# Shared-expert units split into half steps, and part of batch 2's second-FFN routing moved from the attention tail into the attention rounds

A Trainium2 kernel in Tile, reviewed for correctness before it was run.

## The reference

~~~python
import numpy as np
import jax
import jax.numpy as jnp
def _softmax(x, axis=-1):
    return jax.nn.softmax(x, axis=axis)
def _gelu(x):
    return jax.nn.gelu(x, approximate=True)
def _silu(x):
    return jax.nn.silu(x)
def _sigmoid(x):
    return jax.nn.sigmoid(x)
def _layernorm(x, axis=-1, eps=1e-05):
    m = jnp.mean(x, axis=axis, keepdims=True)
    v = jnp.var(x, axis=axis, keepdims=True)
    return (x - m) / jnp.sqrt(v + eps)
def _scatter_add(tgt, idx, src, axis=0):
    return tgt.at[idx].add(src)
def _segment_sum(src, seg, n):
    return jax.ops.segment_sum(src, seg, n)
kernel_name = 'mk_macaron_d1_jaxref_r8_2745a8'
def setup_inputs(seed: int=0):
    np.random.seed(seed)
    _w = jnp.asarray
    def _L0_attn_setup():
        import jax, jax.numpy as jnp
        import numpy as np
        import math
        HIDDEN = 256
        NUM_HEADS = 16
        HEAD_SIZE = HIDDEN // NUM_HEADS
        BATCH = 2
        SEQ = 256
        key = jax.random.key(seed)
        k_x, k_wq, k_bq, k_wo, k_bo = jax.random.split(key, 5)
        scale_in = 1.0 / math.sqrt(HIDDEN)
        return {'x': jax.random.normal(k_x, (BATCH, SEQ, HIDDEN), dtype=jnp.float32), 'Wqkv': jax.random.normal(k_wq, (HIDDEN, 3 * HIDDEN), dtype=jnp.float32) * scale_in, 'bqkv': jax.random.normal(k_bq, (3 * HIDDEN,), dtype=jnp.float32) * 0.01, 'Wo': jax.random.normal(k_wo, (HIDDEN, HIDDEN), dtype=jnp.float32) * scale_in, 'bo': jax.random.normal(k_bo, (HIDDEN,), dtype=jnp.float32) * 0.01}
    _L0_attn_in = _L0_attn_setup()
    def _L0_ffn_setup():
        import jax, jax.numpy as jnp
        import numpy as np
        HIDDEN = 256
        N_EXPERTS = 8
        N_SHARED = 2
        TOP_K = 2
        MOE_FF = 176
        SHARED_FF = N_SHARED * MOE_FF
        SCALE = 2.5
        BATCH, SEQ = (2, 128)
        key = jax.random.key(seed)
        ks = jax.random.split(key, 8)
        s = 0.02
        return {'hidden_states': jax.random.normal(ks[0], (BATCH, SEQ, HIDDEN), jnp.float32), 'gate_w': jax.random.normal(ks[1], (N_EXPERTS, HIDDEN), jnp.float32) * s, 'shared_wg': jax.random.normal(ks[2], (SHARED_FF, HIDDEN), jnp.float32) * s, 'shared_wu': jax.random.normal(ks[3], (SHARED_FF, HIDDEN), jnp.float32) * s, 'shared_wd': jax.random.normal(ks[4], (HIDDEN, SHARED_FF), jnp.float32) * s, 'exp_wg': jax.random.normal(ks[5], (N_EXPERTS, MOE_FF, HIDDEN), jnp.float32) * s, 'exp_wu': jax.random.normal(ks[6], (N_EXPERTS, MOE_FF, HIDDEN), jnp.float32) * s, 'exp_wd': jax.random.normal(ks[7], (N_EXPERTS, HIDDEN, MOE_FF), jnp.float32) * s}
    _L0_ffn_in = _L0_ffn_setup()
    _d = {'L0_attn_x': _L0_attn_in['x'], 'L0_attn_Wqkv': _L0_attn_in['Wqkv'], 'L0_attn_bqkv': _L0_attn_in['bqkv'], 'L0_attn_Wo': _L0_attn_in['Wo'], 'L0_attn_bo': _L0_attn_in['bo'], 'L0_ffn_gate_w': _L0_ffn_in['gate_w'], 'L0_ffn_shared_wg': _L0_ffn_in['shared_wg'], 'L0_ffn_shared_wu': _L0_ffn_in['shared_wu'], 'L0_ffn_shared_wd': _L0_ffn_in['shared_wd'], 'L0_ffn_exp_wg': _L0_ffn_in['exp_wg'], 'L0_ffn_exp_wu': _L0_ffn_in['exp_wu'], 'L0_ffn_exp_wd': _L0_ffn_in['exp_wd']}
    _x0 = _d['L0_attn_x']
    _d['L0_attn_x'] = jax.random.normal(jax.random.fold_in(jax.random.key(seed), 1), (4, 512, 256), dtype=_x0.dtype)
    del _x0
    return _d
def reference(L0_attn_x, L0_attn_Wqkv, L0_attn_bqkv, L0_attn_Wo, L0_attn_bo, L0_ffn_gate_w, L0_ffn_shared_wg, L0_ffn_shared_wu, L0_ffn_shared_wd, L0_ffn_exp_wg, L0_ffn_exp_wu, L0_ffn_exp_wd):
    def _L0_attn_ref(x, Wqkv, bqkv, Wo, bo):
        import jax, jax.numpy as jnp
        import numpy as np
        import math
        HIDDEN = 256
        NUM_HEADS = 16
        HEAD_SIZE = HIDDEN // NUM_HEADS
        BATCH = 2
        SEQ = 256
        b, s, _ = x.shape
        kqv = x @ Wqkv + bqkv
        kqv = kqv.reshape(b, s, 3, NUM_HEADS, HEAD_SIZE)
        q = kqv[:, :, 0]
        k = kqv[:, :, 1]
        v = kqv[:, :, 2]
        scores = jnp.einsum('bsnh,btnh->bnst', k, q) / math.sqrt(HEAD_SIZE)
        ones = jnp.ones_like(scores)
        scores = jnp.triu(scores) + -10000.0 * jnp.tril(ones, k=-1)
        attn = jax.nn.softmax(scores, axis=2)
        out = jnp.einsum('bnkq,bknh->bqnh', attn, v)
        out = out.reshape(b, s, NUM_HEADS * HEAD_SIZE)
        return out @ Wo + bo
    def _L0_ffn_ref(hidden_states, gate_w, shared_wg, shared_wu, shared_wd, exp_wg, exp_wu, exp_wd):
        import jax, jax.numpy as jnp
        import numpy as np
        HIDDEN = 256
        N_EXPERTS = 8
        N_SHARED = 2
        TOP_K = 2
        MOE_FF = 176
        SHARED_FF = N_SHARED * MOE_FF
        SCALE = 2.5
        BATCH, SEQ = (2, 128)
        B, S, D = hidden_states.shape
        T = B * S
        xf = hidden_states.reshape(T, D)
        scores = jax.nn.sigmoid(xf @ gate_w.T)
        topk_w, topk_idx = jax.lax.top_k(scores, TOP_K)
        topk_w = topk_w / (topk_w.sum(axis=-1, keepdims=True) + 1e-20)
        topk_w = topk_w * SCALE
        shared_out = jax.nn.silu(xf @ shared_wg.T) * (xf @ shared_wu.T) @ shared_wd.T
        h = jax.nn.silu(jnp.einsum('td,efd->etf', xf, exp_wg)) * jnp.einsum('td,efd->etf', xf, exp_wu)
        all_out = jnp.einsum('etf,edf->etd', h, exp_wd)
        picked = all_out[topk_idx, jnp.arange(T)[:, None]]
        routed_out = (topk_w[..., None] * picked).sum(axis=1)
        return (shared_out + routed_out).reshape(B, S, D)
    x = L0_attn_x
    x = x + 0.5 * _L0_ffn_ref(_layernorm(x, axis=-1), L0_ffn_gate_w, L0_ffn_shared_wg, L0_ffn_shared_wu, L0_ffn_shared_wd, L0_ffn_exp_wg, L0_ffn_exp_wu, L0_ffn_exp_wd)
    x = x + _L0_attn_ref(_layernorm(x, axis=-1), L0_attn_Wqkv, L0_attn_bqkv, L0_attn_Wo, L0_attn_bo)
    x = x + 0.5 * _L0_ffn_ref(_layernorm(x, axis=-1), L0_ffn_gate_w, L0_ffn_shared_wg, L0_ffn_shared_wu, L0_ffn_shared_wd, L0_ffn_exp_wg, L0_ffn_exp_wu, L0_ffn_exp_wd)
    return x
_drawn_inputs = setup_inputs
def setup_inputs(seed=0):
    import zlib
    import numpy as np
    out = dict(_drawn_inputs(seed))
    spreads = {}
    factors = {'L0_attn_bqkv': 4.878,
     'L0_attn_bo': 5.872,
     'L0_ffn_gate_w': 8.569,
     'L0_ffn_shared_wg': 2.893,
     'L0_ffn_shared_wu': 2.862,
     'L0_ffn_shared_wd': 2.857,
     'L0_ffn_exp_wg': 2.721,
     'L0_ffn_exp_wu': 2.692,
     'L0_ffn_exp_wd': 2.679}
    for name, (base, spread) in spreads.items():
        noise = np.random.default_rng([zlib.crc32(name.encode()), seed]).standard_normal(out[name].shape)
        drawn = base * np.exp(spread * noise) if base else spread * noise
        out[name] = jnp.asarray(drawn.astype(out[name].dtype))
    for name, factor in factors.items():
        out[name] = (out[name] * factor).astype(out[name].dtype)
    return out
~~~

## The kernel before

This version passed the check below.

Parts that the change does not touch are left out, as marked.

~~~python
from contextlib import ExitStack
import concourse.bass as bass
import concourse.tile as tile
from concourse import mybir
from concourse.masks import make_causal_mask, make_identity, make_lower_triangular
from concourse._compat import with_exitstack
F32 = mybir.dt.float32
I32 = mybir.dt.int32
U32 = mybir.dt.uint32
PE = mybir.EngineType.PE
SP = mybir.EngineType.SP
AF = mybir.ActivationFunctionType
ALU = mybir.AluOpType
AX = mybir.AxisListType
PSUM = bass.MemoryType.PSUM
DRAM = bass.MemoryType.DRAM
P = 128
B = 4
S = 512
D = 256
NT = S // P
KD = D // P
H = 16
HD = 16
NG = 4
NH = 2
E = 8
FE = 176
FS = 352
NC = 3
G2 = 2 * FE
FR = FE - P
HP = P // 2
T = B * S
W = D + 16
ROWS = T + P
PADROW = E * ROWS
GROUPS = [range(B), range(B - 1), range(B - 1, B)]
FIRST, MOST, LAST = range(3)
NBS = [len(bs) * S * 2 // P + E - 1 for bs in GROUPS]
NB = max(NBS)
EPS = 1e-5
SCALE = 2.5
MASKED = -10000.0
DROP = -1e30
BIG = 3e38
# ... lines 47 to 49 left out
def macaron(ctx: ExitStack, tc: tile.TileContext, x_in, wqkv_in, bqkv_in, wo_in, bo_in, gate_in,
            swg_in, swu_in, swd_in, egu_in, ewd_in, out):
    nc = tc.nc
    const = ctx.enter_context(tc.tile_pool(name="const", bufs=1))
    work = ctx.enter_context(tc.tile_pool(name="work", bufs=2))
    dram = ctx.enter_context(tc.tile_pool(name="dram", bufs=1, space=DRAM))
    ps = ctx.enter_context(tc.tile_pool(name="ps", bufs=2, space=PSUM))
    ctx.enter_context(tc.manual_schedule())
    def bank(name, tag, bufs=3):
        return ps.tile([P, S], F32, tag=tag, name=name, bufs=bufs)
    def dense(name):
        return bank(name, "dense", 2)
    xs = [const.tile([P, NT, D], F32, name=f"x{b}") for b in range(B)]
    def load_x(b, eng):
        eng.dma_start(out=xs[b], in_=x_in[b].rearrange("(n p) d -> p n d", p=P))
    gw = const.tile([P, KD, E], F32, name="gw")
    wsg = const.tile([P, KD, FS], F32, name="wsg")
    wsu = const.tile([P, KD, FS], F32, name="wsu")
    wsd = const.tile([P, NC, D], F32, name="wsd")
    wgu = const.tile([P, KD, E * G2], F32, name="wgu")
    wd = const.tile([P, 2, E * D], F32, name="wd")
    wqkv = const.tile([P, KD, 3 * D], F32, name="wqkv")
    wo = const.tile([P, KD, D], F32, name="wo")
    bv = const.tile([P, D], F32, name="bv")
    bo = const.tile([P, D], F32, name="bo")
    bqk = const.tile([P, 2, NH], F32, name="bqk")
# ... lines 76 to 95 left out
    ident = const.tile([P, P], F32, name="ident")
    make_identity(nc, ident)
    power = const.tile([P, NT], F32, name="power")
    nc.vector.memset(power, -0.5)
    desc = const.tile([P, E], F32, name="desc")
    for e in range(E):
        nc.vector.memset(desc[:, e:e + 1], float(E - e))
    triangle = const.tile([P, S], F32, name="triangle")
    nc.gpsimd.memset(triangle, 0.0)
    make_causal_mask(nc, triangle[:, S - P:S], mask_val=DROP)
    later = const.tile([P, P], F32, name="later")
    make_lower_triangular(nc, later, val=1.0, diag=False)
    ones = const.tile([P, P], F32, name="ones")
    nc.gpsimd.memset(ones, 1.0)
    nfloor = const.tile([P, NT], F32, name="nfloor")
# ... lines 111 to 115 left out
    def numbers(pool, name, pattern, base=0, channel=0):
        t = pool.tile([P] + [n for _, n in pattern], F32, name=name)
# ... lines 118 to 125 left out
    blank = const.tile([P, W], F32, name="blank")
# ... lines 127 to 130 left out
    ticked = const.tile([1, 1], F32, name="ticked")
    warm = const.tile([P, 1], F32, name="warm")
    nc.scalar.activation(warm, ones[:, 0:1], AF.Exp)
    dispatched, returned = {}, {}
    for g in range(len(GROUPS)):
        dispatched[g] = dram.tile([PADROW + P, W], F32, name=f"dispatched{g}")
        returned[g] = dram.tile([2 * T, D], F32, name=f"returned{g}")
    va = const.tile([P, NT, H, 32], F32, name="va")
    spread = [const.tile([P, NT, 4, 32], F32, name=f"spread{v}") for v in range(2)]
    own = const.tile([P, 2], F32, name="own")
    extra = const.tile([P, 2], F32, name="extra")
    qscale = const.tile([P, 2], F32, name="qscale")
    qbias = const.tile([P, 2, NH], F32, name="qbias")
    kbias = const.tile([P, 2, NH], F32, name="kbias")
# ... lines 145 to 162 left out
    def measure(b, tiles=range(NT)):
        if tiles[0] == 0:
            stats[b] = work.tile([P, NT, 2], F32, tag="mv", name="mv", bufs=4)
        for t in tiles:
            st = work.tile([P, 6], F32, tag="st", name="st", bufs=4)
            nc.vector.bn_stats(st, xs[b][:, t, :])
            nc.vector.bn_aggr(stats[b][:, t, :], st)
    def root(b):
        rs = work.tile([P, NT], F32, tag="rs", name="rs", bufs=4)
        nc.gpsimd.tensor_scalar(rs, stats[b][:, :, 1], EPS, None, ALU.add)
        nc.gpsimd.tensor_tensor(rs, rs, power, ALU.pow)
        roots[b] = rs
    def offset(b):
        shift = work.tile([P, NT], F32, tag="nmr", name="nmr", bufs=4)
        nc.vector.scalar_tensor_tensor(shift, stats[b][:, :, 0], -1.0, roots[b], ALU.mult, ALU.mult)
        shifts[b] = shift
    def scale(b, tiles=range(NT), pool=None):
        if tiles[0] == 0:
            normed[b] = (pool or work).tile([P, NT, W], F32, tag="xn", name="xn", bufs=4 if pool else 2)
        for t in tiles:
            nc.scalar.activation(
                normed[b][:, t, 0:D], xs[b][:, t, :], AF.Identity,
                bias=shifts[b][:, t:t + 1], scale=roots[b][:, t:t + 1],
            )
    def transposed(src, k, dst):
# ... lines 188 to 194 left out
    SYNC = mybir.DependencyInfo(mybir.DependencyClass.Sync, mybir.DependencyReason.DATA)
    def apart(group, members, ins):
        tc.declare_no_dep(ins, group=group, reason="distinct rows")
        tc.add_to_no_dep_group(group, ins)
        members.append(ins)
    def tick():
        nc.gpsimd.memset(ticked, 0.0)
    def after(ins, others):
        for o in others:
            tc.add_manual_dep(ins, o.name, SYNC, reason="rows written through indices")
    def small(tag, shape=(P, NT, E), pool=None):
        if pool:
            return pool.tile(list(shape), F32, tag=f"{tag}w", name=tag)
        return work.tile(list(shape), F32, tag=tag, name=tag)
    def over(v, n):
        return v.unsqueeze(2).to_broadcast([P, n, E])
    def logits(bs, b, half):
        if b == bs[0] and half == 0:
            pl = dense("pl")[:, 0:len(bs) * NT * E]
            tops[bs] = {"pl": pl.rearrange("p (t e) -> p t e", e=E)}
        pl = tops[bs]["pl"]
        for t in (2 * half, 2 * half + 1):
            for k in range(KD):
                nc.tensor.matmul(
# ... lines 219 to 221 left out
                )
    def sigmoid(bs, i, pool=None):
        r = tops[bs]
        if i == 0:
            r["sc"] = small("r_sc", (P, len(bs) * NT, E), pool)
            nc.vector.tensor_scalar(r["sc"], r["pl"], -80.0, None, ALU.max)
            nc.scalar.activation(r["sc"], r["sc"], AF.Exp, scale=-1.0)
        else:
            nc.vector.tensor_scalar(r["sc"], r["sc"], 1.0, None, ALU.add)
            nc.vector.reciprocal(r["sc"], r["sc"])
    def top(bs, n, pool=None):
        r, nt = tops[bs], len(bs) * NT
        if n == 0:
            r["best"] = small("r_best", (P, 2, nt), pool)
            r["hot"] = small("r_hot", (P, 2, nt, E), pool)
            src = r["sc"]
        else:
            src = small("r_rest", (P, nt, E), pool)
            nc.vector.scalar_tensor_tensor(src, r["hot"][:, 0], -4.0, r["sc"], ALU.mult, ALU.add)
# ... lines 241 to 257 left out
    def count(group, b):
        bs = GROUPS[group]
        if b == bs[0]:
            counts[group] = const.tile([P, len(bs) * NT + 1, E], F32, name=f"counts{group}")
            nc.vector.memset(counts[group][:, 0], 0.0)
        cum = counts[group]
        for t in range(NT):
            n = (b - bs[0]) * NT + t
            nc.vector.tensor_tensor(cum[:, n + 1], cum[:, n], tops[b]["both"][:, t], ALU.add)
    def label(b):
        xn = normed[b]
        nc.gpsimd.memset(xn[:, :, D + 2:W], 0.0)
        nc.gpsimd.tensor_copy(xn[:, :, D], token[:, NT * b:NT * (b + 1)])
        nc.gpsimd.tensor_copy(xn[:, :, D + 1], tops[b]["first"])
    def rank(group, b):
        r = tops[b]
# ... lines 274 to 276 left out
        both = r["both"]
        nc.tensor.matmul(pp, lhsT=later, rhs=both.rearrange("p t e -> p (t e)"), start=True, stop=False)
        nc.tensor.matmul(pp, lhsT=ones, rhs=cum.rearrange("p t e -> p (t e)"), start=False, stop=True)
        row = small("r_row")
        nc.vector.tensor_tensor(row, pp.rearrange("p (t e) -> p t e", e=E), first_row, ALU.add)
# ... lines 282 to 285 left out
        at = r["at"] = work.tile([P, 2, NT], U32, tag="r_at", name="r_at")
        nc.vector.tensor_copy(at, dest)
    def gate(group, b):
# ... lines 289 to 293 left out
        g = work.tile([P, 2, NT], F32, tag="gate", name="gate", bufs=B + 1)
# ... lines 295 to 297 left out
        gates[group, b] = g
    def send(group, b, i):
        t, n = i // 2, i % 2
        at = tops[b]["at"]
        tick()
        apart(f"moved{group}", moves[group], nc.gpsimd.indirect_dma_start(
            out=dispatched[group][:], out_offset=bass.IndirectOffsetOnAxis(ap=at[:, n, t:t + 1], axis=0),
            in_=normed[b][:, t, :], in_offset=None,
        ).ins)
    def value(ap, engine, top):
        return nc.values_load(
            ap, engines=[engine], min_val=0, max_val=top,
            skip_runtime_bounds_check_because="the table is made from counts that add up to the tokens",
        )
    tables = {}
    def plan(group, pool=None):
        nb, tiles = NBS[group], len(GROUPS[group]) * NT
        spare, used = None if pool else work.tile([P, S], F32, tag="h", name="spare", bufs=NC + 1), [0]
        def small(name, shape, dt=F32, keep=False):
            if pool or keep:
                return (pool or work).tile(list(shape), dt, tag=f"p_{name}{group}", name=f"p_{name}", bufs=1)
            n = shape[1] * (shape[2] if len(shape) > 2 else 1)
            lo, used[0] = used[0], used[0] + n
            t = spare[:, lo:lo + n]
            return t.rearrange("p (a b) -> p a b", b=shape[2]) if len(shape) > 2 else t
        total = dense("total")[:, 0:E]
        nc.tensor.matmul(total, lhsT=ones, rhs=counts[group][:, tiles], start=True, stop=True)
        apart(f"moved{group}", moves[group], nc.sync.dma_start(
            out=dispatched[group][PADROW:PADROW + P, :], in_=blank
        ).ins)
        pads = small("pads", (P, E), I32, True)
        nc.vector.tensor_tensor(pads, total, first_row[:, 0], ALU.add)
        for e in range(E):
# ... lines 331 to 353 left out
        nc.vector.scalar_tensor_tensor(row, ex, float(ROWS), row, ALU.mult, ALU.add)
        rows_i = small("rows", (P, nb), I32, True)
        nc.vector.tensor_scalar(rows_i, row, float(PADROW), None, ALU.min)
        gu_i = small("gu", (P, nb), I32, True)
        nc.vector.tensor_scalar(gu_i, ex, E - 1.0, float(G2), ALU.min, ALU.mult)
        d_i = small("d", (P, nb), I32, True)
        nc.vector.tensor_scalar(d_i, ex, E - 1.0, float(D), ALU.min, ALU.mult)
        number = small("number", (P, nb), keep=True)
        nc.vector.tensor_scalar(number, ex, -1.0, float(E), ALU.mult, ALU.add)
        tables[group] = rows_i, gu_i, d_i, number
    def experts(fp, groups, beside):
        pairs = [(g, list(range(j, min(j + 2, NBS[g])))) for g in groups for j in range(0, NBS[g], 2)]
        AHEAD = 3
        xbs, wrs, ids, xTs, hTs = {}, {}, {}, {}, {}
        hbs = [fp.tile([P, 3, P], F32, name=f"hb{i}") for i in range(2)]
        for hb in hbs:
            nc.vector.memset(hb[:, 1], 0.0)
        def load(p):
            g, js = pairs[p]
            xb = fp.tile([P, 2, W], F32, tag="xb", name="xb", bufs=5)
# ... lines 374 to 378 left out
            if len(js) > 1:
                wr = wrs[p] = fp.tile([P, D], F32, tag="wr", name="wr", bufs=AHEAD + 4)
                o = value(tables[g][2][0:1, js[1]:js[1] + 1], SP, (E - 1) * D)
                nc.sync.dma_start(out=wr[HP:HP + FR], in_=ewd_in[P:FE, bass.ds(o, D)])
        def turn_rows(p):
            g, js = pairs[p]
            xb, n, j = xbs.pop(p), len(js), js[0]
            pt = bank("xt", "b").rearrange("p (i k q) -> p i k q", i=2, k=KD)
            for i in range(n):
                for k in range(KD):
                    nc.tensor.transpose(pt[:, i, k], xb[:, i, k * P:(k + 1) * P], ident)
            xT = fp.tile([P, 2, KD, P], F32, tag="xT", name="xT", bufs=2)
            nc.scalar.copy(xT[:, 0:n], pt[:, 0:n])
            xTs[p] = xT
            second = fp.tile([P, 2], F32, tag="second", name="second", bufs=3)
# ... lines 394 to 396 left out
            to = fp.tile([P, 2], U32, tag="to", name="to", bufs=6)
# ... lines 398 to 401 left out
        def gate_up(p):
            g, js = pairs[p]
            xT, n = xTs.pop(p), len(js)
            a = fp.tile([P, 2, FE], F32, tag="ab", name="ab", bufs=2)
            hb = hbs[p % 2]
            gus = []
            for i, j in enumerate(js):
                gu = bank("gu", "a")
                gus.append(gu)
                o = value(tables[g][1][0:1, j:j + 1], PE, (E - 1) * G2)
                for k in range(KD):
# ... lines 413 to 418 left out
            for i, gu in enumerate(gus):
                for c, lo, hi in ((2 * i, 0, P), (1, P, FE)):
                    at = i * HP if c == 1 else 0
                    nc.vector.tensor_tensor(
                        hb[:, c, at:at + hi - lo], a[:, i, lo:hi], gu[:, FE + lo:FE + hi], ALU.mult
                    )
        def turn_hidden(p):
# ... lines 426 to 429 left out
            hT = fp.tile([P, 3, P], F32, tag="hT", name="hT", bufs=2)
            nc.vector.tensor_copy(hT[:, 0:n + 1], pt[:, 0:n + 1])
            hTs[p] = hT
        def down(p):
            g, js = pairs[p]
            hT, n, to = hTs.pop(p), len(js), ids.pop(p)
            pys = [bank("yb", "b")[:, 0:D] for _ in js]
            os = [value(tables[g][2][0:1, j:j + 1], PE, (E - 1) * D) for j in js]
            for i, o in enumerate(os):
                nc.tensor.matmul(pys[i], lhsT=hT[:, 2 * i], rhs=wd[:, 0, bass.ds(o, D)], start=True, stop=False)
            rests = [wd[0:FR, 1, bass.ds(os[0], D)]]
            if n > 1:
                rests.append(wrs.pop(p)[HP:HP + FR])
            for i, rest in enumerate(rests):
                r = slice(i * HP, i * HP + FR)
                nc.tensor.matmul(pys[i], lhsT=hT[r, 1], rhs=rest, start=False, stop=True)
            y = fp.tile([P, 2, D], F32, tag="yb", name="yb", bufs=3)
            for i in range(n):
                (nc.vector.tensor_copy if i else nc.scalar.copy)(y[:, i], pys[i])
                tick()
                apart(f"back{g}", backs[g], nc.gpsimd.indirect_dma_start(
                    out=returned[g][:], out_offset=bass.IndirectOffsetOnAxis(ap=to[:, i:i + 1], axis=0),
                    in_=y[:, i], in_offset=None, bounds_check=2 * T - 1, oob_is_err=False,
                ).ins)
        N = len(pairs)
# ... lines 455 to 465 left out
    def fetch(group, b, pool=None, both=False):
        ys = fetched[group, b] = (pool or work).tile(
            [P, 2, NT, D], F32, tag="ys", name="ys", bufs=B if pool else 1
        )
        for q in range(NT // 2):
            for n in range(2):
                lo = n * T + b * S + 2 * q * P
                ins = (nc.scalar if both and n else nc.sync).dma_start(
                    out=ys[:, n, 2 * q:2 * q + 2],
                    in_=returned[group][lo:lo + 2 * P, :].rearrange("(t p) d -> p t d", p=P),
# ... lines 476 to 481 left out
                ALU.mult, ALU.add,
            )
    def weighted(group, b, i):
        t, n = i // 2, i % 2
        y = fetched[group, b][:, n, t]
        nc.scalar.mul(y, y, gates[group, b][:, n, t:t + 1])
    def joined(group, b, i):
        t, n = i // 2, i % 2
        nc.gpsimd.tensor_tensor(xs[b][:, t], xs[b][:, t], fetched[group, b][:, n, t], ALU.add)
    def store(b, q):
        nc.sync.dma_start(
            out=out[b, 2 * q * P:(2 * q + 2) * P, :].rearrange("(n p) d -> p n d", p=P),
            in_=xs[b][:, 2 * q:2 * q + 2],
        )
    hs, pending, waiting = {}, [], []
    UNITS = NC + 2
    def shared(b, i, silu):
        xnT = rowsT[b]
        if i < NC:
            c, m = i, rows_of(i)
            gs = []
            for w in (wsg, wsu):
                gs.append(bank("gs", "a"))
                for k in range(KD):
                    nc.tensor.matmul(
                        gs[-1][:m], lhsT=w[:, k, c * P:c * P + m], rhs=xnT[:, k, :],
                        start=(k == 0), stop=(k == KD - 1),
                    )
            def gated():
                h = hs[b, c] = work.tile([P, S], F32, tag="h", name="h", bufs=NC + 1)
                if silu:
                    nc.scalar.activation(h[:m], gs[0][:m], AF.Silu)
                else:
                    nc.scalar.activation(h[:m], gs[0][:m], AF.Tanh, scale=0.5)
                    nc.vector.scalar_tensor_tensor(h[:m], h[:m], 1.0, gs[0][:m], ALU.add, ALU.mult)
                nc.vector.scalar_tensor_tensor(
                    h[:m], h[:m], 1.0 if silu else 0.5, gs[1][:m], ALU.mult, ALU.mult
                )
            return gated
        q = i - NC
        po = dense("po").rearrange("p (i d) -> p i d", d=D)
        for i in range(2):
            t = 2 * q + i
            for c in range(NC):
                m = rows_of(c)
                nc.tensor.matmul(
                    po[:, i, :], lhsT=hs[b, c][:m, t * P:(t + 1) * P], rhs=wsd[:m, c, :],
                    start=(c == 0), stop=(c == NC - 1),
                )
        def added():
            xv = xs[b][:, 2 * q:2 * q + 2, :]
            nc.vector.scalar_tensor_tensor(xv, po, 0.5, xv, ALU.mult, ALU.add)
        return added
    def flush():
        while pending:
            pending.pop(0)()
    def fill(silu=True, lag=1):
        flush()
        pending.append(shared(*waiting.pop(0), silu))
        if not lag:
            flush()
    def wait_with(*bs):
        todo = [[(b, i) for i in range(UNITS)] for b in bs]
        waiting.extend(todo[0][:NC])
        for n, units in enumerate(todo):
            if n + 1 < len(todo):
                waiting.append(todo[n + 1][0])
            waiting.extend(units[NC:])
            if n + 1 < len(todo):
                waiting.extend(todo[n + 1][1:NC])
    LEAD = 10
    PER = 2 * NT
    TILES = [0, 3, 2, 1]
    def attention(ap, beside):
        xnTs, qs, ks, mxs, oTs, prs, os = {}, {}, {}, {}, {}, {}, {}
        pqs, pvs, pys = {}, {}, {}
        wes, sums, ats, aTs, avs = {}, {}, {}, {}, {}
        def turn_in(b, k):
            if k == 0:
                xnTs[b] = work.tile([P, KD, S], F32, tag="xnT", name="xnT")
            transposed(normed[b], k, xnTs[b])
        def project(b, half, s, k):
            if k == 0:
                pqs[b] = dense("pq")
            pq, c0 = pqs[b], s * D + half * P
            nc.tensor.matmul(
                pq, lhsT=wqkv[:, k, c0:c0 + P], rhs=xnTs[b][:, k, :], start=(k == 0), stop=(k == KD - 1)
            )
            if k < KD - 1:
                return
            name = ("qT", "kT")[s]
            to = ap.tile([P, 2, S], F32, tag=name, name=name, bufs=3)
            for v in range(2):
                if s == 0:
                    bias, scale = qbias[:, v, half:half + 1], qscale[:, v:v + 1]
                else:
                    bias, scale = kbias[:, v, half:half + 1], own[:, v:v + 1]
                nc.scalar.activation(to[:, v], pq, AF.Identity, bias=bias, scale=scale)
            (qs, ks)[s][b, half] = to
        def values(b, i, n):
            if n == 0:
# ... lines 583 to 595 left out
        def behind(b):
            bh = ap.tile([P, 2, H, 1 + HD], F32, tag="behind", name="behind")
            live = va[:, :, :, 0:1 + HD]
            nc.gpsimd.tensor_tensor(bh[:, 1], live[:, 2], live[:, 3], ALU.add)
            nc.gpsimd.tensor_tensor(bh[:, 0], live[:, 1], bh[:, 1], ALU.add)
            sums[b] = [bh[:, 0], bh[:, 1], live[:, 3]]
        def bias(b, q):
            xv = xs[b][:, 2 * q:2 * q + 2]
            nc.gpsimd.tensor_tensor(xv, xv, bo.unsqueeze(1).to_broadcast([P, 2, D]), ALU.add)
        def rows(r):
            return slice(32 * r, 32 * r + 32)
        def max_pair(w, pair):
            b, g, t = w // 16, w // 4 % 4, TILES[w % 4]
            half, v, n = g // 2, g % 2, (t + 1) * P
            if w % 16 == 0 and pair == 0:
                mxs[b] = ap.tile([P, NT, H], F32, tag="mx", name="mx", bufs=2)
            h = 4 * g + 2 * pair
            scs = []
            for i in range(2):
                r = rows(2 * pair + i)
                scs.append(bank("sm", "a")[:, :n])
                nc.tensor.matmul(
                    scs[i], lhsT=qs[b, half][r, v, t * P:n], rhs=ks[b, half][r, v, 0:n],
                    start=True, stop=True,
                )
            for i, sc in enumerate(scs):
# ... lines 622 to 638 left out
        def exp_pair(w, pair):
            b, g, c = w // 16, w // 4 % 4, w % 4
            half, v, n = g // 2, g % 2, S - c * P
            if w not in prs:
                prs[w] = ap.tile([P, 4, n], F32, tag=f"pr{c}", name=f"pr{c}", bufs=2 if c < 1 else 1)
            pr = prs[w]
            for i in (2 * pair, 2 * pair + 1):
                sc = bank("se", "b")
                nc.tensor.matmul(
                    sc[:, :n], lhsT=ks[b, half][rows(i), v, c * P:(c + 1) * P],
                    rhs=qs[b, half][rows(i), v, c * P:S], start=True, stop=True,
                )
                nc.scalar.activation(pr[:, i], sc[:, :n], AF.Exp)
            dg = pr[:, 2 * pair:2 * pair + 2, 0:P]
            nc.gpsimd.affine_select(
                out=dg, in_=dg, compare_op=ALU.is_ge, fill=0.0,
                base=0, pattern=[[0, 2], [1, P]], channel_multiplier=-1,
            )
        def weigh(j, c):
# ... lines 658 to 660 left out
            av = avs[j]
            pr = prs.pop(4 * j + c)
            for r in range(4):
                nc.tensor.matmul(
# ... lines 665 to 667 left out
            if c == NT - 1:
                if g == 0:
                    oTs[b] = ap.tile([P, NG, S], F32, tag="oT", name="oT")
                nc.scalar.copy(oTs[b][:, g, :], av)
        def masked_weight(b):
            we = ap.tile([P, NT, H], F32, tag="we", name="we", bufs=1)
# ... lines 674 to 677 left out
            nc.scalar.activation(we, we, AF.Exp)
            wes[b] = we
            os[b] = ap.tile([P, NT, H, 1 + HD], F32, tag="o", name="o")
        def masked(b, t):
            pw = dense("pw")[:, 0:H * (1 + HD)].rearrange("p (h d) -> p h d", d=1 + HD)
            nc.tensor.matmul(pw, lhsT=later, rhs=va[:, t, :, 0:1 + HD], start=True, stop=(t == NT - 1))
            if t < NT - 1:
                nc.tensor.matmul(pw, lhsT=ones, rhs=sums[b][t], start=False, stop=True)
            nc.vector.tensor_tensor(
                os[b][:, t], pw, wes[b][:, t].unsqueeze(2).to_broadcast([P, H, 1 + HD]), ALU.mult
            )
        def normalize(b, t):
            if t == 0:
                ats[b] = ap.tile([P, NT, D], F32, tag="at", name="at")
            pa = dense("pa")
            for g in range(NG):
                nc.tensor.transpose(pa[:, g * P:(g + 1) * P], oTs[b][:, g, t * P:(t + 1) * P], ident)
            o = os[b][:, t]
            nc.vector.tensor_tensor(o, o, pa.rearrange("p (h d) -> p h d", d=32)[:, :, 0:1 + HD], ALU.add)
            rc = ap.tile([P, H], F32, tag="rc", name="rc", bufs=2)
            nc.vector.reciprocal(rc, o[:, :, 0])
            nc.gpsimd.tensor_tensor(
                ats[b][:, t].rearrange("p (h d) -> p h d", d=HD), o[:, :, 1:1 + HD],
                rc.unsqueeze(2).to_broadcast([P, H, HD]), ALU.mult,
            )
        def turn(b, k):
            if k == 0:
                aTs[b] = work.tile([P, KD, S], F32, tag="fT", name="aT")
            transposed(ats[b], k, aTs[b])
        def output(b, i, n):
            if n == 0:
                pys[b] = dense("py").rearrange("p (j d) -> p j d", d=D)
            py, t = pys[b], 2 * i + n
            for k in range(KD):
                nc.tensor.matmul(
                    py[:, n], lhsT=aTs[b][:, k, t * P:(t + 1) * P], rhs=wo[:, k, :],
                    start=(k == 0), stop=(k == KD - 1),
                )
            if n == 1:
                xv = xs[b][:, 2 * i:2 * i + 2]
                nc.vector.tensor_tensor(xv, xv, py, ALU.add)
        def at_round(s, f, *args):
            beside.setdefault(s, []).append((f, args))
        NW = 16 * B
        for j in range(4 * B - 1):
            for c in range(NT):
                at_round(PER * (j + 1) + c, weigh, j, c)
        for b in range(B):
# ... lines 726 to 741 left out
            if b < B - 2:
                for s, f, *args in (
                    (37, normalize, 0), (38, normalize, 1), (39, normalize, 2), (42, normalize, 3),
                    (44, turn, 0), (45, turn, 1), (52, output, 0, 0), (53, output, 0, 1),
                    (55, output, 1, 0), (55, output, 1, 1),
                ):
                    at_round(r0 + s, f, b, *args)
            elif b < B - 1:
                for s, f, *args in (
                    (37, normalize, 0), (38, normalize, 1), (39, normalize, 2), (42, normalize, 3),
                    (44, turn, 0), (44, turn, 1), (45, output, 0, 0), (45, output, 0, 1),
                    (46, output, 1, 0), (46, output, 1, 1),
# ... lines 754 to 767 left out
        fetch(FIRST, 0)
        fill()
        fill()
        flush()
        for t in (0, 1):
            merge(FIRST, 0, t)
            measure(0, (t,))
        for i in range(NT, 2 * NT):
            weighted(FIRST, 0, i)
            joined(FIRST, 0, i)
        fill()
        measure(0, (2, 3))
        root(0)
        fill()
        offset(0)
        scale(0)
        fill()
        for k in range(KD):
            turn_in(0, k)
        for s in range(2):
            for k in range(KD):
                project(0, 0, s, k)
        at_round(-8, flush)
        for s in range(2):
            for k in range(KD):
                at_round(-8 + 2 * s + k, project, 0, 1, s, k)
        for i in range(2):
            for n in range(2):
                at_round(-4 + 2 * i + n, values, 0, i, n)
        run(-LEAD, 2 * NW)
        b, j = B - 1, 4 * B - 1
        top((b - 1,), 1)
        count(MOST, b - 1)
        label(b - 1)
        for c in range(NT):
            weigh(j, c)
        fill()
        rank(MOST, b - 1)
        for i in range(2 * NT):
            send(MOST, b - 1, i)
        gate(MOST, b - 1)
        fill()
        normalize(b, 0)
        normalize(b, 1)
        normalize(b, 2)
        normalize(b, 3)
        fill()
        for k in range(KD):
            turn(b, k)
        plan(MOST)
        fill()
        for n in range(2):
            output(b, 0, n)
        measure(b, (0, 1))
        fill()
        for n in range(2):
            output(b, 1, n)
        measure(b, (2, 3))
        root(b)
    def turn_out(b, k, pool=None, tag="fT"):
        if k == 0:
            rowsT[b] = (pool or work).tile([P, KD, S], F32, tag=tag, name="fT", bufs=2)
        transposed(normed[b], k, rowsT[b])
    def start(fp):
        def turned(b):
            for k in range(KD):
                turn_out(b, k, fp if b < 2 else None)
        def scored(bs):
            for b in bs:
                for half in range(2):
                    logits(bs, b, half)
        def choose(bs, pool=None):
            sigmoid(bs, 1, pool)
            for n in range(2):
                top(bs, n, pool)
            for b in bs:
                count(FIRST, b)
        def scatter(b):
            rank(FIRST, b)
            label(b)
            for i in range(2 * NT):
                send(FIRST, b, i)
            gate(FIRST, b)
        def units(n):
            for _ in range(n):
                fill()
        wait_with(*range(B))
        measure(0)
        root(0)
        measure(1, (0, 1))
        offset(0)
        scale(0, pool=fp)
        measure(1, (2, 3))
        root(1)
        turned(0)
        offset(1)
        scale(1, pool=fp)
        measure(2)
        root(2)
        scored((0,))
        measure(3)
        root(3)
        sigmoid((0,), 0)
        turned(1)
        offset(2)
        offset(3)
        for b in (2, 3):
            scale(b, pool=fp)
        blanks()
        choose((0,))
        scored((1,))
        scatter(0)
        sigmoid((1,), 0)
        turned(2)
        choose((1,))
        turned(3)
        scored((2, 3))
        scatter(1)
        sigmoid((2, 3), 0, fp)
        units(1)
        choose((2, 3), fp)
# ... lines 889 to 891 left out
        units(1)
        plan(FIRST, fp)
        units(2)
        constants()
        units(6)
        flush()
    kept = dram.tile([P, KD, S], F32, name="kept")
    def keep(b):
        nc.sync.dma_start(out=kept, in_=rowsT[b])
    def fetch_kept(b):
        rowsT[b] = work.tile([P, KD, S], F32, tag="xnT", name="kT")
        nc.sync.dma_start(out=rowsT[b], in_=kept)
    with tc.tile_pool(name="experts0", bufs=1) as fp:
        start(fp)
        n = (NBS[FIRST] + 1) // 2
        experts(fp, [FIRST], {s: [(fill,)] for s in (n, n + 1, n + 2)})
    beside = {}
    def at_round(s, f, *args):
        beside.setdefault(s, []).append((f, args))
    for b in range(1, B):
        r0 = 8 * NT * b
        at_round(r0 - 44 if b > 1 else -LEAD, fetch, FIRST, b)
        for i in range(2 * NT):
            at_round(r0 - 39 + i, weighted, FIRST, b, i)
# ... lines 916 to 918 left out
        at_round(r0 - 29, root, b)
        at_round(r0 - 27, offset, b)
        for i in range(2):
            at_round(r0 - 26 + i, scale, b, (2 * i, 2 * i + 1))
    for b in range(B - 2):
        r0 = 8 * NT * b
        for t in range(NT):
            at_round(r0 + 55 + t, measure, b, (t,))
        at_round(r0 + 59, root, b)
        at_round(r0 + 61, offset, b)
        for i in range(2):
            at_round(r0 + 62 + i, scale, b, (2 * i, 2 * i + 1))
            at_round(r0 + 68 + i, turn_out, b, i)
            at_round(r0 + 71, logits, (b,), b, i)
        at_round(r0 + 72, sigmoid, (b,), 0)
        at_round(r0 + 73, sigmoid, (b,), 1)
        at_round(r0 + 74, top, (b,), 0)
        at_round(r0 + 75, top, (b,), 1)
        at_round(r0 + 76, count, MOST, b)
        at_round(r0 + 76, label, b)
        at_round(r0 + 77, rank, MOST, b)
        for i in range(2 * NT):
            at_round(r0 + 78 + i, send, MOST, b, i)
        at_round(r0 + 86, gate, MOST, b)
    b, r0 = B - 2, 8 * NT * (B - 2)
    for t in range(NT):
        at_round(r0 + 47 + t, measure, b, (t,))
    at_round(r0 + 51, root, b)
    at_round(r0 + 53, offset, b)
    for i in range(2):
        at_round(r0 + 54 + i, scale, b, (2 * i, 2 * i + 1))
        at_round(r0 + 56, turn_out, b, i)
        at_round(r0 + 59, logits, (b,), b, i)
    at_round(r0 + 60, sigmoid, (b,), 0)
    at_round(r0 + 61, sigmoid, (b,), 1)
    at_round(r0 + 62, top, (b,), 0)
    at_round(70, wait_with, 0)
    for s in (73, 78, 81, 86, 93):
        at_round(s, fill, False, 0)
    at_round(102, keep, 1)
    at_round(113, fetch_kept, 1)
    at_round(117, wait_with, 1)
    for s in (118, 121, 124, 127):
        at_round(s, fill, False)
    at_round(127, wait_with, 2)
    at_round(127, wait_with, 3)
    with tc.tile_pool(name="attention", bufs=1) as ap:
        attention(ap, beside)
    with tc.tile_pool(name="experts2", bufs=1) as fp:
        b = B - 1
        steps = {}
        def at_step(s, f, *args):
            steps.setdefault(s, []).append((f, *args))
        at_step(0, offset, b)
        at_step(0, scale, b)
        at_step(0, fill)
        at_step(1, flush)
        for k in range(KD):
            at_step(2, turn_out, b, k, None, "xnT")
        for half in range(2):
            at_step(3, logits, (b,), b, half)
        at_step(4, sigmoid, (b,), 0)
        at_step(5, sigmoid, (b,), 1)
        for n in range(2):
            at_step(5 + n, top, (b,), n)
        at_step(6, count, LAST, b)
        at_step(6, label, b)
        at_step(7, rank, LAST, b)
        for i in range(2 * NT):
            at_step(8 + i // 2, send, LAST, b, i)
        at_step(8, gate, LAST, b)
        at_step(9, plan, LAST, fp)
        n = (NBS[MOST] + 1) // 2 + (NBS[LAST] + 1) // 2
        for s in (10, 11, 12, n, n + 1):
            at_step(s, fill)
        at_step(13, flush)
        at_step(n + 2, flush)
        n = (NBS[MOST] + 1) // 2 + 2
        for c in range(B - 1):
            at_step(n + c, fetch, MOST, c, fp)
            for t in range(NT):
                at_step(n + 2 + 2 * c + t // 2, merge, MOST, c, t)
                if t % 2:
                    at_step(n + 2 + 2 * c + t // 2, store, c, t // 2)
        experts(fp, [MOST, LAST], steps)
        fetch(LAST, b, fp, True)
        for q in range(NT // 2):
            merge(LAST, b, 2 * q)
# ... lines 1007 to 1010 left out
def kernel(**inputs):
# ... lines 1012 to 1029 left out
    }
    nc = bacc.Bacc("TRN2", target_bir_lowering=False, num_devices=1)
    arrays, args = {}, []
    for name, v in given.items():
        v = np.ascontiguousarray(v)
        arrays[f"in_{name}"] = v
        args.append(nc.dram_tensor(f"in_{name}", v.shape, mybir.dt.from_np(v.dtype), kind="ExternalInput").ap())
    args.append(nc.dram_tensor("out", (B, S, D), F32, kind="ExternalOutput").ap())
    with tile.TileContext(nc) as tc:
        macaron(tc, *args)
    r = run_bass_kernel_spmd(nc, [arrays], core_ids=[0])
    return r.results[0]["out"]
~~~

## The change

The change evens out PE work at the end of attention. Each shared-expert unit of batch 1 in rounds 118 to 127 is issued as two half units in separate rounds, instead of one block. The routing of batch 2 for the `MOST` group from `top 1` on (second choice, counts, ranks, plan and the first two sends) moves into rounds 124 to 127, so the tail after `run` is shorter. The last batch's `normalize` also does its final multiply on VectorE instead of GpSimd.

~~~diff
--- before.py
+++ after.py
@@ -499,9 +499,10 @@
         xnT = rowsT[b]
         if i < NC:
             c, m = i, rows_of(i)
             gs = []
-            for w in (wsg, wsu):
+            def products(n):
+                w = (wsg, wsu)[n]
                 gs.append(bank("gs", "a"))
                 for k in range(KD):
                     nc.tensor.matmul(
                         gs[-1][:m], lhsT=w[:, k, c * P:c * P + m], rhs=xnT[:, k, :],
@@ -516,12 +517,12 @@
                     nc.vector.scalar_tensor_tensor(h[:m], h[:m], 1.0, gs[0][:m], ALU.add, ALU.mult)
                 nc.vector.scalar_tensor_tensor(
                     h[:m], h[:m], 1.0 if silu else 0.5, gs[1][:m], ALU.mult, ALU.mult
                 )
-            return gated
+            return products, gated
         q = i - NC
         po = dense("po").rearrange("p (i d) -> p i d", d=D)
-        for i in range(2):
+        def products(i):
             t = 2 * q + i
             for c in range(NC):
                 m = rows_of(c)
                 nc.tensor.matmul(
@@ -530,17 +531,30 @@
                 )
         def added():
             xv = xs[b][:, 2 * q:2 * q + 2, :]
             nc.vector.scalar_tensor_tensor(xv, po, 0.5, xv, ALU.mult, ALU.add)
-        return added
+        return products, added
     def flush():
         while pending:
             pending.pop(0)()
     def fill(silu=True, lag=1):
         flush()
-        pending.append(shared(*waiting.pop(0), silu))
+        products, post = shared(*waiting.pop(0), silu)
+        for n in range(2):
+            products(n)
+        pending.append(post)
         if not lag:
             flush()
+    opened = []
+    def half(silu=True):
+        if not opened:
+            flush()
+            opened.append(shared(*waiting.pop(0), silu))
+            opened[0][0](0)
+        else:
+            products, post = opened.pop()
+            products(1)
+            post()
     def wait_with(*bs):
         todo = [[(b, i) for i in range(UNITS)] for b in bs]
         waiting.extend(todo[0][:NC])
         for n, units in enumerate(todo):
@@ -695,9 +709,9 @@
             o = os[b][:, t]
             nc.vector.tensor_tensor(o, o, pa.rearrange("p (h d) -> p h d", d=32)[:, :, 0:1 + HD], ALU.add)
             rc = ap.tile([P, H], F32, tag="rc", name="rc", bufs=2)
             nc.vector.reciprocal(rc, o[:, :, 0])
-            nc.gpsimd.tensor_tensor(
+            (nc.gpsimd if b < B - 1 else nc.vector).tensor_tensor(
                 ats[b][:, t].rearrange("p (h d) -> p h d", d=HD), o[:, :, 1:1 + HD],
                 rc.unsqueeze(2).to_broadcast([P, H, HD]), ALU.mult,
             )
         def turn(b, k):
@@ -795,27 +809,20 @@
             for n in range(2):
                 at_round(-4 + 2 * i + n, values, 0, i, n)
         run(-LEAD, 2 * NW)
         b, j = B - 1, 4 * B - 1
-        top((b - 1,), 1)
-        count(MOST, b - 1)
-        label(b - 1)
         for c in range(NT):
             weigh(j, c)
-        fill()
-        rank(MOST, b - 1)
-        for i in range(2 * NT):
+        for i in range(2, 2 * NT):
             send(MOST, b - 1, i)
         gate(MOST, b - 1)
         fill()
-        normalize(b, 0)
-        normalize(b, 1)
-        normalize(b, 2)
-        normalize(b, 3)
+        fill()
+        for t in range(NT):
+            normalize(b, t)
         fill()
         for k in range(KD):
             turn(b, k)
-        plan(MOST)
         fill()
         for n in range(2):
             output(b, 0, n)
         measure(b, (0, 1))
@@ -943,24 +950,28 @@
     b, r0 = B - 2, 8 * NT * (B - 2)
     for t in range(NT):
         at_round(r0 + 47 + t, measure, b, (t,))
     at_round(r0 + 51, root, b)
-    at_round(r0 + 53, offset, b)
+    at_round(r0 + 52, offset, b)
     for i in range(2):
-        at_round(r0 + 54 + i, scale, b, (2 * i, 2 * i + 1))
-        at_round(r0 + 56, turn_out, b, i)
-        at_round(r0 + 59, logits, (b,), b, i)
-    at_round(r0 + 60, sigmoid, (b,), 0)
-    at_round(r0 + 61, sigmoid, (b,), 1)
-    at_round(r0 + 62, top, (b,), 0)
+        at_round(r0 + 53 + i, scale, b, (2 * i, 2 * i + 1))
+        at_round(r0 + 55, turn_out, b, i)
+        at_round(r0 + 57, logits, (b,), b, i)
+        at_round(r0 + 58 + i, sigmoid, (b,), i)
+        at_round(r0 + 59 + i, top, (b,), i)
+        at_round(r0 + 62 + i, send, MOST, b, i)
+    at_round(r0 + 60, count, MOST, b)
+    at_round(r0 + 60, label, b)
+    at_round(r0 + 61, rank, MOST, b)
+    at_round(r0 + 61, plan, MOST)
     at_round(70, wait_with, 0)
     for s in (73, 78, 81, 86, 93):
         at_round(s, fill, False, 0)
     at_round(102, keep, 1)
     at_round(113, fetch_kept, 1)
     at_round(117, wait_with, 1)
-    for s in (118, 121, 124, 127):
-        at_round(s, fill, False)
+    for s in (118, 119, 120, 121, 122, 123, 125, 127):
+        at_round(s, half, False)
     at_round(127, wait_with, 2)
     at_round(127, wait_with, 3)
     with tc.tile_pool(name="attention", bufs=1) as ap:
         attention(ap, beside)
~~~

## The check

The check is the build for the chip, then a run in the instruction-level simulator with its race detector on. The run must end, and the outputs must be finite and agree with the reference within bounds. The ways it can end:

A. it passes
B. a data race: two accesses to the same memory (SBUF, PSUM or DRAM) that nothing orders, a PSUM bank conflict among them
C. a semaphore race: a wait that different increments can meet, or an increment or clear that is not ordered with a wait and can change what the wait sees
D. deadlock or hang: instructions wait on each other for ever, whether the build finds the cycle, the simulator stops, or the run times out
E. NaN or inf turns up in an output or on the way
F. wrong values: finite, but they differ from the reference by more than the check allows
G. a read of memory that was never written or still holds another tile's data, or an access out of bounds
H. the build refuses the kernel: no space, an operand or instruction that the hardware rules do not allow, or a check of the builder such as low-precision accumulation
I. the chip stops the program with an error

## The review, before the run

Round numbers below use b = B - 2 = 2, so r0 = 64. `beside[s]` is a list filled by `append`. The code already relies on append order within a round: two `logits` halves share a round and half 0 allocates `pl`; `turn_out` k = 0 allocates `rowsT`.

**Routing order, least trusted.** The new loop holds
`at_round(r0 + 58 + i, sigmoid, (b,), i)` and
`at_round(r0 + 59 + i, top, (b,), i)`.
- Trip i = 0 puts `sigmoid 0` in round 122 and `top 0` in round 123.
- Trip i = 1 puts `sigmoid 1` in round 123 and `top 1` in round 124.

Round 123 therefore holds `top 0` first and `sigmoid 1` second.

`sigmoid 0` leaves `r["sc"] = exp(-logit)`. Only `sigmoid 1` adds one and takes the reciprocal. `top 0` sets `src = r["sc"]`, so it takes the maximum of exp(-logit), which is the expert with the lowest score. `best[:, 0]` becomes an exponential that can exceed 1.

`sigmoid 1` then rewrites `sc` in place, and `top 1` subtracts 4 at the wrong hot entry. It picks the true best expert as second choice. The gate puts most weight on the worst expert whenever exp(-min logit) is large.

Tile orders the read and the in-place rewrite as the code issues them, so no race is reported. The old code used rounds 124, 125 and 126 for `sigmoid 0`, `sigmoid 1` and `top 0`. The `experts2` steps also share step 5 between `sigmoid 1` and `top 0`, but append `sigmoid` first.

Size of the error: gate weights are about 0.02 × 8.57 = 0.17, so logits have a spread near 2.7 over 256 normalised inputs. The routed term after 0.5 × 2.5 is a few tenths, against outputs of order one. All 512 tokens of batch 2 are affected, a quarter of the output. Everything stays finite because logits are clamped at -80.

**Counts and addresses under the wrong choice.** The two hot entries are still distinct (the -4 penalty against sigmoids in (0, 1)), so two rows per token are counted. The totals, `NBS` and the plan stay in bounds.

**`plan` and `send`.** `count` at 124 follows `top 1` in list order, and `rank` and `plan` follow at 125. Counts for batches 0 and 1 were made at rounds 76 and 108. Sends 0 and 1 run at 126 and 127, and 2 to 7 in the tail, eight in all.

**Tag `h`, 4 slots.** Batch 1 holds three tiles and `spare` in `plan` takes the fourth. It fits.

**Half units.** Eight `half` calls make four units, as the four fills did. Five tail fills and six step fills consume the remaining 1 + 5 + 5 = 11 units. `gs[0]` holds one "a" bank across a round. Even if `max_pair` still ran, its two banks fit beside it in three.

**`po` across 125 to 127.** Its two accumulation groups share a bank, but the first has stopped before the second starts. The Trainium skill's PSUM page says a starting matmul clears written bits and not data, so the first result survives.

**Dense banks, 2.** `av` of j = 14 (if dense) and `pl` overlap at 121 to 122. `po` starts after `rank` and `plan` have released theirs. A `masked` call between `logits` and `sigmoid 0` would deadlock; those rounds are in omitted lines, so some doubt remains.

**`xn`, `fT`, `xnT`.** `normed[2]` at 117 reuses the slot of the second FFN's `normed[0]`, read long before. `fetch_kept` is unchanged.

**Name reuse.** `for half in range(2)` in the `experts2` part rebinds the function `half`, but only after the function objects were stored in `beside`.

**`normalize` on VectorE.** All operands are in SBUF, with the same shapes as on GpSimd. It is safe.

Chances: A 4%, B 2%, C 1%, D 6%, E 1%, F 83%, G 1%, H 1%, I 1%.

Forecast: F.

## The result

The version gave wrong values.

~~~text
output 0 (4, 512, 256): relative error 1.826e-01 (under 2e-2 is asked for); farthest at (2, 49, 105): -1.1625169515609741 for 1.2940577268600464
~~~

## The repair

A later version passed the same check. Against the failing version:

~~~diff
--- before.py
+++ after.py
@@ -951,20 +951,21 @@
     for t in range(NT):
         at_round(r0 + 47 + t, measure, b, (t,))
     at_round(r0 + 51, root, b)
     at_round(r0 + 52, offset, b)
     for i in range(2):
         at_round(r0 + 53 + i, scale, b, (2 * i, 2 * i + 1))
         at_round(r0 + 55, turn_out, b, i)
         at_round(r0 + 57, logits, (b,), b, i)
         at_round(r0 + 58 + i, sigmoid, (b,), i)
-        at_round(r0 + 59 + i, top, (b,), i)
         at_round(r0 + 62 + i, send, MOST, b, i)
+    for n in range(2):
+        at_round(r0 + 59 + n, top, (b,), n)
     at_round(r0 + 60, count, MOST, b)
     at_round(r0 + 60, label, b)
     at_round(r0 + 61, rank, MOST, b)
     at_round(r0 + 61, plan, MOST)
     at_round(70, wait_with, 0)
     for s in (73, 78, 81, 86, 93):
         at_round(s, fill, False, 0)
     at_round(102, keep, 1)
     at_round(113, fetch_kept, 1)
~~~

## Why

**The fault.** The change put `sigmoid` and `top` for batch 2 into one loop, shifted by one round:

`at_round(r0 + 58 + i, sigmoid, (b,), i)`
`at_round(r0 + 59 + i, top, (b,), i)`

`b` is `B - 2` = 2, so `r0` is 64. The trip i = 0 appends `sigmoid 0` to round 122 and `top 0` to round 123. The trip i = 1 appends `sigmoid 1` to round 123 and `top 1` to round 124. `at_round` appends to a list, so round 123 holds `top 0` in front of `sigmoid 1`. Schedules in the passing version already lean on that order: step 5 of `experts2` holds `sigmoid 1`, then `top 0`, appended that way round.

`sigmoid 0` leaves exp(-logit) in `r["sc"]`. Only `sigmoid 1` adds one and takes the reciprocal, in place. `top 0` uses `src = r["sc"]` and so ranks exponentials, where the largest belongs to the expert with the lowest logit.

Take a token with lowest logit -3 and highest 3, chosen for illustration. The exponentials are about 20.1 and 0.05, so the first choice is the worst expert. `sigmoid 1` then turns them into about 0.047 and 0.953. `top 1` adds -4 at the worst expert and picks the true best one second. If `gate` (partly left out) normalises the two picks as the reference does, the worst expert gets 20.1 / (20.1 + 0.953), about 0.955 of the weight.

**Why the check saw it only in the values.** Tile orders the read and the in-place rewrite of `sc` as the code issues them, and adds the wait that the data needs. No race exists; the order itself is wrong. The two choices stay different experts and the exponent is bounded by the clamp at -80, so the result is finite. The message fits: relative error 1.826e-01, with the farthest element at (2, 49, 105). That lies in batch 2, the only batch whose routing moved.

**The repair.** It deletes the `top` line from the shared loop and adds, after that loop:

`for n in range(2):`
`    at_round(r0 + 59 + n, top, (b,), n)`

The round numbers are unchanged. Round 123 now lists `sigmoid 1` first and `top 0` second, so `top 0` reads finished sigmoids. `top 1` still precedes `count` and `label` in round 124, because its loop comes before their `at_round` lines. This cures the fault and does not merely silence the check.

The `send` line stays in the first loop, in rounds 126 and 127, and its order is not affected. The other parts of the change (`half`, the split `products`, `normalize` on VectorE, `plan` in round 125, the shorter tail) are identical in the version that passed, so none of them caused the failure.

**Not settled.** The message gives one element and one overall figure, so it does not show that batches 0, 1 and 3 were right in the failing run. Parts of `top` and `gate` are left out, so the exact wrong weights cannot be worked out.

## On a chip

The fault would give wrong values on a chip too: the program itself orders the maximum before the reciprocal, and correct synchronisation keeps that order. This rests on the kernel's code; no chip run is shown.

## The review in hindsight

The review was right in letter and cause. The deciding step was to write out both trips of the merged loop with numbers: "Round 123 therefore holds `top 0` first and `sigmoid 1` second." It then asked what `sc` holds between the two halves of `sigmoid`, and placed the damage in batch 2, where the farthest element turned out to be.

It also explained why no race would be reported and why nothing would become infinite, which separated F from B and E.

Its remaining doubt was a deadlock over the dense banks, through lines that are left out. The repaired version keeps that layout and passes, so the doubt is closed by a run. Its sentence on the gate weights went a little beyond the lines printed, since part of `gate` is left out.

## What to carry to other kernels

When work is scheduled by appending to per-round lists, the order inside a round is the order of the append calls, provided the runner walks each list from front to back. Merging two staged loops into one with shifted round numbers can put the consumer of stage i in front of the producer of stage i + 1 in the same round. Write out each round's list trip by trip and compare it with the old order, above all where a tile is rewritten in place between stages. Neither dependency tracking nor a race detector objects to a wrong but well-ordered program; here it took the comparison of values, or a reading of the lists, to show it.
